# A change to a kernel

A Trainium2 kernel in raw Bass. Each change is traced through the code before it is run; then its result is given, and at the end why.

## The inputs

From the reference program:

~~~python
kernel_name = 'mk_audio_tower_d1_tok_audfeat1024_r4_b59509'
~~~

The reference program's inputs, by name, type and shape:

~~~text
x: float32 [64, 1, 750]
L0_tok_w1: float32 [32, 1, 15]
L0_tok_b1: float32 [32]
L0_tok_w2: float32 [64, 32, 7]
L0_tok_b2: float32 [64]
L0_tok_w3: float32 [256, 64, 9]
L0_tok_b3: float32 [256]
L0_tok_w4: float32 [256, 8, 3]
L0_tok_b4: float32 [256]
L0_tok_w5: float32 [256, 256, 1]
L0_tok_b5: float32 [256]
L0_tok_rope_freqs: float32 [8]
L0_tok_norm_w: float32 [256]
L0_attn_w_qkv: float32 [256, 3072]
L0_attn_w_out: float32 [1024, 256]
L0_attn_b_out: float32 [256]
L0_attn_ln_gamma: float32 [256]
L0_attn_ln_beta: float32 [256]
L0_ffn_Wg: float32 [256, 8]
L0_ffn_W1: float32 [8, 256, 512]
L0_ffn_W2: float32 [8, 512, 256]
~~~

## The kernel

This version passes the check below. Parts that the changes do not touch are left out, as marked.

~~~python
from contextlib import ExitStack
import concourse.bass as bass
from concourse import mybir
F32 = mybir.dt.float32
F32R = mybir.dt.float32r
BF16 = mybir.dt.bfloat16
ALU = mybir.AluOpType
ACT = mybir.ActivationFunctionType
AX = mybir.AxisListType
P = 128
CLIPS = 64
FRAMES = 5
DIM = 256
KC = DIM // P
HEADS, HEAD_DIM = 32, 32
INNER = HEADS * HEAD_DIM
HC = INNER // P
EXPERTS, HIDDEN = 8, 512
HK = HIDDEN // P
Q4 = 4
GROUP_CLIPS = 6
GT = GROUP_CLIPS * FRAMES
GROUPS = -(-CLIPS // GROUP_CLIPS)
STACKS = -(-GROUPS // Q4)
SLOTS = STACKS * P
TOK = GROUPS * GT
FULL_GROUPS = CLIPS // GROUP_CLIPS
REST_CLIPS = CLIPS - FULL_GROUPS * GROUP_CLIPS
C1, K1, S1, PAD1 = 32, 15, 8, 7
PER = 4
WINDOW = S1 * (PER - 1) + K1
WINDOW_ROWS = 64
L1 = 94
BLOCKS = 24
C2, K2, PAD2 = 64, 7, 3
L2 = 24
C3, K3, S3, PAD3 = 256, 9, 5, 4
PAIRS = (K3 + 1) // 2
H2_COLS = PAD3 + L2 + 1
BANK = 512
C1_STEP = BANK // CLIPS
C_PARTS = BLOCKS // C1_STEP
PAIR_COUNT = HC // 2
UNITS = STACKS * PAIR_COUNT
DEPTH = 3
SCOLS = 2 * GT
PROJ_BANK = 4
SHARED_PV = 3
OUT_BANK = (7, 3, 0)
TURN_BANK = (7, 7, 7)
UP_BANK = (1, 2, 3, 0)
WARM = (5, 3, 20, 4, 0, 0)
POOL_STORES = (1, 3, 5)
RAW_SLOTS, SPLIT_SLOTS = 4, 3
ECOLS = KC * HIDDEN + HK * DIM
PIECES = 4
PIECE = ECOLS // PIECES
SCALE = float(HEAD_DIM) ** -0.5
PI = 3.14159265358979
TWO_PI_HI, TWO_PI_MID, TWO_PI_LO = 6.28125, 1.9353071693331003e-03, 1.025271e-11
ROUNDER = 12582912.0
LN_EPS, RMS_EPS, ATT_EPS, TOP_EPS = 1e-5, 1e-8, 1e-6, 1e-8
COL_B1, COL_B2, COL_B3, COL_B4, COL_FRAME, COL_FREQ, COL_PHASE, COL_SIGN, SMALL = 0, 1, 2, 4, 6, 7, 39, 71, 103
ROW_NORM, ROW_BOUT, ROW_GAMMA, ROW_BETA, ROW_B5, ROWS = range(6)
def unit_of(u):
    s, p = divmod(u, PAIR_COUNT)
    return s, p, min(Q4, GROUPS - Q4 * s)
def pv_bank(u):
    return 0 if u < SHARED_PV or u == UNITS - 2 else PROJ_BANK
def build(nc, xw, small, w2, w3, w45, rows, consts, w_qkv, w_out, W1, W2, out):
    with ExitStack() as ctx:
        def sb(name, shape, dt=F32, life=ctx):
            return life.enter_context(nc.sbuf_tensor(name, shape, dt))
        def sem(name):
            return ctx.enter_context(nc.semaphore(name))
        with ExitStack() as conv:
            xw_s = sb("xw_s", [WINDOW_ROWS, P + BLOCKS * CLIPS], life=conv)
            w2_s = sb("w2_s", [P, 2, C2], life=conv)
            w3_s = sb("w3_s", [P, PAIRS, C3], life=conv)
            w45_s = sb("w45_s", [P, KC * 3 * P + KC * DIM], life=conv)
            h1 = sb("h1", [P, (BLOCKS + 1) * CLIPS], life=conv)
            h2 = sb("h2", [P, H2_COLS, CLIPS], life=conv)
            h3 = sb("h3", [P, KC, FRAMES + 2, CLIPS], life=conv)
            h4 = sb("h4", [P, KC, SLOTS], life=conv)
        raw = sb("raw", [P, RAW_SLOTS, ECOLS])
        w4_s = w45_s[:, 0:KC * 3 * P].rearrange("p (m j o) -> p m j o", m=KC, j=3)
        w5_s = w45_s[:, KC * 3 * P:].rearrange("p (k o) -> p k o", k=KC)
        sb("conv_rest", [P, 1280])
        with ExitStack() as early:
            qkv_raw = sb("qkv_raw", [P, KC, 3 * INNER], life=early)
        att_hi = sb("att_hi", [P, HC, SLOTS], F32R)
        att_lo = sb("att_lo", [P, HC, SLOTS], F32R)
        with ExitStack() as early:
            qkv_hi = sb("qkv_hi", [P, KC, 3 * INNER], F32R, life=early)
            qkv_lo = sb("qkv_lo", [P, KC, 3 * INNER], F32R, life=early)
        exp_hi = sb("exp_hi", [P, SPLIT_SLOTS, ECOLS], F32R)
        exp_lo = sb("exp_lo", [P, SPLIT_SLOTS, ECOLS], F32R)
        with ExitStack() as early:
            qT = sb("qT", [P, HC, TOK], life=early)
            kT = sb("kT", [P, HC, TOK], life=early)
            v_s = sb("v_s", [P, STACKS, INNER], life=early)
        hid_hi = sb("hid_hi", [P, 2 * HK, SLOTS], F32R)
        hid_lo = sb("hid_lo", [P, 2 * HK, SLOTS], F32R)
# ... lines 104 to 107 left out
        wout_lo = sb("wout_lo", [P, HC, DIM], F32R)
        small_s = sb("small_s", [P, SMALL])
        ones_s = sb("ones_s", [1, P])
        rows_s = sb("rows_s", [P, ROWS, DIM])
# ... lines 112 to 139 left out
        gate_lo = sb("gate_lo", [P, KC, EXPERTS], F32R)
        zeros = sb("zeros", [P, BANK], BF16)
        logit = sb("logit", [P, STACKS, EXPERTS])
        gmax = sb("gmax", [P, STACKS])
        gsum = sb("gsum", [P, STACKS])
        gprob = sb("gprob", [P, STACKS, 16])
        gtop = sb("gtop", [P, STACKS, 8])
        gfind = sb("gfind", [P, STACKS, 8])
        gleft = sb("gleft", [P, STACKS, 16])
        comb = sb("comb", [P, STACKS, EXPERTS])
        ps = ctx.enter_context(nc.psum_tensor("ps", [P, 8, BANK], F32))
        ld_x = [sem(f"ld_x{c}") for c in range(C_PARTS)]
        ld_small, ld_w2, ld_w3, ld_w45 = sem("ld_small"), sem("ld_w2"), sem("ld_w3"), sem("ld_w45")
        ld_rows, ld_consts = sem("ld_rows"), sem("ld_consts")
        ld_qkv = [sem(f"ld_qkv{i}") for i in range(6)]
        ld_raw = [sem(f"ld_raw{i}") for i in range(RAW_SLOTS)]
        pad_zero, end_zero = sem("pad_zero"), sem("end_zero")
        const_ready, prob_zero = sem("const_ready"), sem("prob_zero")
        conv1_mm, conv1_act = sem("conv1_mm"), sem("conv1_act")
        conv2_mm, conv2_act, conv2_up = sem("conv2_mm"), sem("conv2_act"), sem("conv2_up")
        conv3_mm, conv3_act = sem("conv3_mm"), sem("conv3_act")
        conv4_mm, conv4_act = sem("conv4_mm"), sem("conv4_act")
        conv5_mm, conv5_act = sem("conv5_mm"), sem("conv5_act")
        angle, sines, table_ready = sem("angle"), sem("sines"), sem("table_ready")
        gate_split, zeros_ready = sem("gate_split"), sem("zeros_ready")
        rope_part, rope_y = sem("rope_part"), sem("rope_y")
        squares, rstd_var = sem("squares"), sem("rstd_var")
        root = [sem(f"root{i}") for i in range(4)]
        stat_ready = [None] + [sem(f"stat_ready{i}") for i in range(1, 4)]
        mv_ready = [None] + [sem(f"mv_ready{i}") for i in range(1, 4)]
        h_ready = sem("h_ready")
        xn_ready, xT_mm, xT_high, xT_low = sem("xn_ready"), sem("xT_mm"), sem("xT_high"), sem("xT_low")
        raw_low_pool = sem("raw_low_pool")
        qkv_high, qkv_low, qkv_low_pool = sem("qkv_high"), sem("qkv_low"), sem("qkv_low_pool")
        proj_mm, proj_out = sem("proj_mm"), sem("proj_out")
# ... lines 175 to 184 left out
        def v(s, *halves):
            return ("project", [("v", s, half) for half in halves])
        def qk(p, first=0, end=4):
            return ("project", [(kind, hc) for hc in (2 * p, 2 * p + 1) for kind in "qk"][first:end])
        plan = [v(0, 0), ("turn 1", 1), v(0, 1), ("turn 1", 2), qk(0),
                ("scores", 0), qk(1),
# ... lines 191 to 205 left out
        def done_before(kind, step):
            return sum(what == kind for what, _ in plan[:plan.index(step)])
        piece_order = [4, 5, 0, 2, 1, 3]
        DVE_LOW = 4
        def piece_of(it):
            if it[0] == "v":
                return 4 + it[2]
            return (0 if it[0] == "q" else 2) + it[1] // 4
        split_after = {u: [] for u in range(UNITS)}
        for n in range(PIECES * (1 + SPLIT_SLOTS)):
            split_after[n if n < PIECES else PIECES + 1 + (n - PIECES) // 2].append(divmod(n, PIECES))
        def for_pool(j, piece):
            return 1 <= j <= SPLIT_SLOTS and piece % 2 == 1
        def low_count(j, pieces, of_pool):
            order = [divmod(n, PIECES) for n in range(PIECES * j + pieces)]
            return sum(for_pool(*it) == of_pool for it in order)
        def steps_of(u):
            at = plan.index(("scores", u))
            end = plan.index(("scores", u + 1)) if u + 1 < UNITS else len(plan)
            return plan[at + 1:end]
        def moving(x, kc, first=0, end=GROUPS):
            return x[:, kc, :].rearrange("p (g t) -> p g t", t=32)[:, first:end, 0:GT]
        def down_at(e, s):
            if e == EXPERTS - 1:
                return ps[:, (6, 7, 0)[s], 0:DIM]
            return ps[:, 4 + 2 * (e % 2) + s // 2, DIM * (s % 2):DIM * (s % 2) + DIM]
        def pads(x):
            g = x.rearrange("p n (g t) -> p n g t", t=32)
            return g[:, :, 0:GROUPS, GT:], g[:, :, GROUPS, :]
        def product(pe, dst, pairs, start=True):
            for i, ((w_hi, w_lo), (x_hi, x_lo)) in enumerate(pairs):
                pe.matmul(dst, w_hi, x_hi, start=(start and i == 0), stop=False)
                pe.matmul(dst, w_hi, x_lo, start=False, stop=False)
                last = pe.matmul(dst, w_lo, x_hi, start=False, stop=(i == len(pairs) - 1))
            return last
        def att_copy(dst, u):
            s, p, quads = unit_of(u)
            base = pv_bank(u)
            d = dst[:, 2 * p:2 * p + 2, P * s:P * (s + 1)].rearrange("p c (q i) -> p q c i", q=Q4)
            a = ps[:, base:base + Q4, 0:SCOLS].rearrange("p q (c t) -> p q c t", t=GT)
            return d[:, 0:quads, :, 0:GT], a[:, 0:quads]
# ... lines 247 to 249 left out
        def _(sp):
            for c in range(C_PARTS):
                a = slice(P + BANK * c if c else 0, P + BANK * (c + 1))
                sp.dma_start(xw_s[:, a], xw[:, a]).then_inc(ld_x[c], 16)
                if c == 0:
                    sp.dma_start(small_s[:], small).then_inc(ld_small, 16)
            sp.dma_start(w2_s[:], w2).then_inc(ld_w2, 16)
            sp.dma_start(w3_s[:], w3).then_inc(ld_w3, 16)
            qkv_v = w_qkv.rearrange("(k p) n -> p k n", p=P)
            def load_qkv(some):
                for i in some:
                    a = slice(BANK * i, BANK * (i + 1))
                    sp.dma_start(qkv_raw[:, :, a], qkv_v[:, :, a]).then_inc(ld_qkv[i], 16)
            load_qkv(piece_order[0:2])
            sp.dma_start(w45_s[:], w45).then_inc(ld_w45, 16)
            sp.dma_start(rows_s[:].rearrange("p a b -> p (a b)"), rows.broadcast_to([P, ROWS * DIM])).then_inc(ld_rows, 16)
            load_qkv(piece_order[2:6])
            sp.dma_start(consts_s[:], consts).then_inc(ld_consts, 16)
            sp.wait_ge(conv5_mm, STACKS)
            for j in range(EXPERTS + 1):
                slot = j % RAW_SLOTS
                if j >= RAW_SLOTS:
                    sp.wait_ge(raw_high, PIECES * (j - RAW_SLOTS + 1))
                    sp.wait_ge(raw_low, low_count(j - RAW_SLOTS, PIECES, False))
                    if j > RAW_SLOTS:
                        sp.wait_ge(raw_low_pool, low_count(j - RAW_SLOTS, PIECES, True))
                if j == 0:
                    sp.dma_start(raw[:, slot, :].rearrange("p (k d) -> p k d", k=HC),
                                 w_out.rearrange("(k p) d -> p k d", p=P)).then_inc(ld_raw[slot], 32)
                    continue
                e = j - 1
                sp.dma_start(raw[:, slot, 0:KC * HIDDEN].rearrange("p (k n) -> p k n", k=KC),
                             W1[e].rearrange("(k p) n -> p k n", p=P)).then_inc(ld_raw[slot], 16)
                sp.dma_start(raw[:, slot, KC * HIDDEN:].rearrange("p (k n) -> p k n", k=HK),
                             W2[e].rearrange("(k p) n -> p k n", p=P)).then_inc(ld_raw[slot], 16)
            for g in range(GROUPS):
                s, q = divmod(g, Q4)
                if g in POOL_STORES:
                    continue
                sp.wait_ge(mixed, STACKS * (EXPERTS - 1) + s + 1)
                n = min(GT, CLIPS * FRAMES - GT * g)
                sp.dma_start(out_rows[GT * g:GT * g + n, :], h[32 * q:32 * q + n, s, :]).then_inc(stored, 16)
            by_pool = len(POOL_STORES)
            sp.wait_ge(stored, 16 * (GROUPS - by_pool))
            sp.wait_ge(stored_pool, 16 * by_pool)
        @block.tensor
        def _(pe):
            def keep_warm(n, bank, columns=BANK):
                for _ in range(n):
                    pe.matmul(ps[:, bank, 0:columns], zeros[:, 0:P], zeros[:, 0:columns], start=True, stop=True)
            pe.wait_ge(zeros_ready, 1)
            keep_warm(WARM[0], 7)
            for c in range(C_PARTS):
                pe.wait_ge(ld_x[c], 16)
                pe.matmul(ps[:, c, :], xw_s[:, 0:P], xw_s[:, P + BANK * c:P + BANK * (c + 1)], start=True, stop=True)\
                  .then_inc(conv1_mm, 1)
            pe.wait_ge(ld_w2, 16)
            pe.wait_ge(pad_zero, 1)
            pe.wait_ge(end_zero, 1)
            for c in range(C_PARTS):
                pe.wait_ge(conv1_act, c + 1)
                for b in range(2):
                    at = (C1_STEP * c + b) * CLIPS
                    mm = pe.matmul(ps[0:C2, 3 + c, :], w2_s[:, b, :], h1[:, at:at + BANK], start=(b == 0), stop=(b == 1))
                mm.then_inc(conv2_mm, 1)
            keep_warm(WARM[1], 7)
            pe.wait_ge(ld_w3, 16)
            pe.wait_ge(pad_zero, 3)
            pe.wait_ge(conv2_act, C_PARTS)
            pe.wait_ge(conv2_up, C_PARTS)
            for m in range(KC):
                for j in range(PAIRS):
                    k = P if 2 * j + 1 < K3 else C2
                    x = h2[0:k, 2 * j:2 * j + S3 * (FRAMES - 1) + 1:S3, :]
                    mm = pe.matmul(ps[:, 6 + m, 0:FRAMES * CLIPS], w3_s[0:k, j, P * m:P * (m + 1)], x,
                                   start=(j == 0), stop=(j == PAIRS - 1))
                mm.then_inc(conv3_mm, 1)
            pe.wait_ge(ld_w45, 16)
            for m in range(KC):
                pe.wait_ge(conv3_act, m + 1)
                for j in range(3):
                    mm = pe.matmul(ps[:, m, 0:FRAMES * CLIPS], w4_s[:, m, j, :], h3[:, m, j:j + FRAMES, :],
                                   start=(j == 0), stop=(j == 2))
                mm.then_inc(conv4_mm, 1)
            pe.wait_ge(const_ready, 1)
            pe.wait_ge(ld_rows, 16)
            for s in range(STACKS):
                pe.matmul(ps[:, 2 + s, 0:DIM], ones_s[:], rows_s[0:1, ROW_B5, :], start=True, stop=False)
            pe.wait_ge(conv4_act, KC)
            for s in range(STACKS):
                for k in range(KC):
                    mm = pe.matmul(ps[:, 2 + s, 0:DIM], h4[:, k, P * s:P * (s + 1)], w5_s[:, k, :],
                                   start=False, stop=(k == KC - 1))
                mm.then_inc(conv5_mm, 1)
            def turn(n, s, bank):
                pe.wait_ge(xn_ready, STACKS * n + s + 1)
                for k in range(KC):
                    mm = pe.transpose(ps[:, bank, P * k:P * (k + 1)], xn[:, s, P * k:P * (k + 1)], ident_s)
                mm.then_inc(xT_mm, 1)
            def split_ready(n):
                pe.wait_ge(xT_high, n)
                pe.wait_ge(xT_low, n)
            def project(some):
                for it in some:
                    i = item_at[it]
                    piece = piece_order.index(piece_of(it)) + 1
                    pe.wait_ge(qkv_high, piece)
                    if piece <= DVE_LOW:
                        pe.wait_ge(qkv_low, piece)
                    else:
                        pe.wait_ge(qkv_low_pool, piece - DVE_LOW)
                    if i >= 4:
                        pe.wait_ge(proj_out, i - 3)
                    bank = PROJ_BANK + i % 4
                    if it[0] == "v":
                        _, s, half = it
                        at = 2 * INNER + half * BANK
                        mm = product(pe, ps[:, bank, :],
                                     [((xT_hi[:, k, P * s:P * (s + 1)], xT_lo[:, k, P * s:P * (s + 1)]),
                                       (qkv_hi[:, k, at:at + BANK], qkv_lo[:, k, at:at + BANK])) for k in range(KC)])
                    else:
                        at = (0 if it[0] == "q" else INNER) + it[1] * P
                        mm = product(pe, ps[:, bank, 0:TOK],
                                     [((qkv_hi[:, k, at:at + P], qkv_lo[:, k, at:at + P]),
                                       (moving(xT_hi, k), moving(xT_lo, k))) for k in range(KC)])
                    mm.then_inc(proj_mm, 1)
            def scores(u):
                s, p, quads = unit_of(u)
# ... lines 378 to 388 left out
                for hcl in range(2):
                    for q in range(quads):
                        g = Q4 * s + q
                        for b in range(Q4):
                            rows_ = slice(32 * b, 32 * b + 32)
                            mm = pe.matmul(ps[32 * q:32 * q + GT, b, GT * hcl:GT * (hcl + 1)],
                                           qT[rows_, 2 * p + hcl, GT * g:GT * (g + 1)],
                                           kT[rows_, 2 * p + hcl, GT * g:GT * (g + 1)],
                                           start=False, stop=True, skip_group_check=True)
                mm.then_inc(score_mm, 1)
            def pv(u):
                s, p, quads = unit_of(u)
# ... lines 401 to 411 left out
                else:
                    pe.wait_ge(att_high, u if u < UNITS - 2 else u - 1)
                    pe.wait_ge(att_low, u if u < UNITS - 2 else u - 1)
                base = pv_bank(u)
                for hcl in range(2):
                    for b in range(Q4):
                        head = 4 * (2 * p + hcl) + b
                        for q in range(quads):
                            mm = pe.matmul(ps[32 * b:32 * b + 32, base + q, GT * hcl:GT * (hcl + 1)],
                                           v_s[32 * q:32 * q + GT, s, 32 * head:32 * head + 32],
                                           probT[32 * q:32 * q + GT, u % DEPTH, 2 * b + hcl, 0:GT],
                                           start=True, stop=True)
                mm.then_inc(pv_mm, 1)
            def out_project(s):
                pe.wait_ge(att_high, PAIR_COUNT * (s + 1))
# ... lines 427 to 446 left out
            for what, arg in plan:
# ... lines 448 to 469 left out
                elif what == "warm":
                    pe.wait_ge(out_read, outs)
                    keep_warm(arg, 7)
            def up(e, first=0, end=GROUPS):
                pe.wait_ge(raw_high, PIECES * (e + 1) + PIECES // 2)
                pe.wait_ge(raw_low, low_count(e + 1, PIECES // 2, False))
# ... lines 476 to 478 left out
                for m in range(HK):
# ... lines 480 to 485 left out
                    for k in range(KC):
                        at = k * HIDDEN + P * m
                        x = [t[:, k, 32 * first:] if last else moving(t, k, first, end) for t in (xT_hi, xT_lo)]
                        pairs.append(((exp_hi[:, slot, at:at + P], exp_lo[:, slot, at:at + P]), x))
                    mm = product(pe, ps[:, UP_BANK[n % 4], GT * first:GT * first + P if last else GT * end], pairs)
                    if end == GROUPS:
                        mm.then_inc(up_mm, 1)
            def gate(s):
                a = slice(P * s, P * (s + 1))
                product(pe, ps[:, 6, EXPERTS * s:EXPERTS * (s + 1)],
                        [((xT_hi[:, k, a], xT_lo[:, k, a]), (gate_hi[:, k, :], gate_lo[:, k, :]))
                         for k in range(KC)]).then_inc(gate_mm, 1)
            def down(e):
# ... lines 499 to 506 left out
                for s in range(STACKS):
                    pairs = []
                    for k in range(HK):
                        at = KC * HIDDEN + k * DIM
                        n = HK * (e % 2) + k
                        pairs.append(((hid_hi[:, n, P * s:P * (s + 1)], hid_lo[:, n, P * s:P * (s + 1)]),
                                      (exp_hi[:, slot, at:at + DIM], exp_lo[:, slot, at:at + DIM])))
                    product(pe, down_at(e, s), pairs).then_inc(down_mm, 1)
            split_ready(STACKS + 2)
# ... lines 516 to 530 left out
                down(e)
        @block.scalar
        def _(act):
            b1 = small_s[:, COL_B1:COL_B1 + 1]
            act.wait_ge(ld_small, 16)
            for c in range(C_PARTS):
                act.wait_ge(conv1_mm, c + 1)
                at, n = (C1_STEP * c + 1) * CLIPS, BANK
                if c == C_PARTS - 1:
                    n = BANK - CLIPS
                    act.activation(h1[0:64, at + n:at + BANK], ps[0:64, c, n:BANK], ACT.Gelu, bias=b1[0:64, :])
                act.activation(h1[:, at:at + n], ps[:, c, 0:n], ACT.Gelu, bias=b1).then_inc(conv1_act, 1)
            act.wait_ge(pad_zero, 2)
            for c in range(C_PARTS):
                act.wait_ge(conv2_mm, c + 1)
                at = PAD3 + C1_STEP * c
                act.activation(h2[0:C2, at:at + C1_STEP, :].rearrange("p a b -> p (a b)"), ps[0:C2, 3 + c, :], ACT.Gelu,
                               bias=small_s[0:C2, COL_B2:COL_B2 + 1]).then_inc(conv2_act, 1)
            act.wait_ge(angle, 8)
            act.activation(table[:], ang[:, 5, :], ACT.Sin).then_inc(sines, 1)
            for m in range(KC):
                act.wait_ge(conv3_mm, m + 1)
                act.activation(h3[:, m, 1:1 + FRAMES, :].rearrange("p a b -> p (a b)"), ps[:, 6 + m, 0:FRAMES * CLIPS],
                               ACT.Gelu, bias=small_s[:, COL_B3 + m:COL_B3 + m + 1]).then_inc(conv3_act, 1)
            act.wait_ge(pad_zero, 4)
            for m in range(KC):
                act.wait_ge(conv4_mm, m + 1)
                bias = small_s[:, COL_B4 + m:COL_B4 + m + 1]
                src = ps[:, m, 0:FRAMES * CLIPS].rearrange("p (t b) -> p b t", t=FRAMES)
                dst = h4[:, m, :].rearrange("p (g i) -> p g i", i=32)
                full = FULL_GROUPS * GROUP_CLIPS
                act.activation(dst[:, 0:FULL_GROUPS, 0:GT].rearrange("p g (b t) -> p g b t", t=FRAMES),
                               src[:, 0:full, :].rearrange("p (g b) t -> p g b t", b=GROUP_CLIPS), ACT.Gelu, bias=bias)
                act.activation(dst[:, FULL_GROUPS, 0:REST_CLIPS * FRAMES].rearrange("p (b t) -> p b t", t=FRAMES),
                               src[:, full:CLIPS, :], ACT.Gelu, bias=bias).then_inc(conv4_act, 1)
            for s in range(STACKS):
                act.wait_ge(conv5_mm, s + 1)
                act.activation(x5[:, s, :], ps[:, 2 + s, 0:DIM], ACT.Gelu).then_inc(conv5_act, 1)
            for s in range(STACKS):
                act.wait_ge(rope_y, s + 1)
                act.activation(xn[:, s, :], ropa[:, s, :], ACT.Square, accum_out=ssq[:, s:s + 1]).then_inc(squares, 1)
            def turned(n, s, bank):
                act.wait_ge(xT_mm, STACKS * n + s + 1)
                src = ps[:, bank, 0:KC * P].rearrange("p (k i) -> p k i", k=KC)
                act.activation(xT_hi[:, :, P * s:P * (s + 1)], src, ACT.Copy).then_inc(xT_high, 1)
            def copy_out(some):
                for it in some:
                    i = item_at[it]
                    act.wait_ge(proj_mm, i + 1)
                    bank = PROJ_BANK + i % 4
                    if it[0] == "v":
                        dst, src = v_s[:, it[1], BANK * it[2]:BANK * (it[2] + 1)], ps[:, bank, :]
                    else:
                        dst, src = (qT if it[0] == "q" else kT)[:, it[1], :], ps[:, bank, 0:TOK]
                    act.activation(dst, src, ACT.Copy).then_inc(proj_out, 1)
            def exponentials(u):
                act.wait_ge(s_shift, u + 1)
                e = prob[:, u % DEPTH, :, 0:GT]
                act.activation(e, e, ACT.Exp, scale=SCALE).then_inc(s_exp, 1)
            def attended(u):
                act.wait_ge(pv_mm, u + 1)
                if u == 0:
                    act.wait_ge(att_zero, 1)
                dst, src = att_copy(att_hi, u)
                act.activation(dst, src, ACT.Copy).then_inc(att_high, 1)
            def split(j, piece):
                act.wait_ge(ld_raw[j % RAW_SLOTS], 32 * (j // RAW_SLOTS + 1))
                if j >= 1:
                    if j <= SPLIT_SLOTS:
                        act.wait_ge(proj_mm, len(items))
                    else:
                        act.wait_ge(down_mm, STACKS * (j - SPLIT_SLOTS))
                a = slice(PIECE * piece, PIECE * (piece + 1))
                dst = wout_hi[:].rearrange("p k d -> p (k d)") if j == 0 else exp_hi[:, (j - 1) % SPLIT_SLOTS, :]
                act.activation(dst[:, a], raw[:, j % RAW_SLOTS, a], ACT.Copy).then_inc(raw_high, 1)
            def follow(steps):
                for what, arg in steps:
                    if what == "project":
                        copy_out(arg)
                    elif what == "turn 1":
                        turned(0, arg, arg)
                    elif what == "pv":
                        attended(arg)
                    elif what == "turn 2":
                        turned(1, arg, TURN_BANK[arg])
# ... lines 616 to 623 left out
            for e in range(EXPERTS):
                for m in range(HK):
                    n = HK * e + m
                    act.wait_ge(up_mm, n + 1)
                    if n >= 2:
                        act.wait_ge(sq_done, n - 1)
                        act.wait_ge(hid_high, n - 1)
                    ahead = TOK if e else 2 * Q4 * GT
                    if e == 0:
                        act.activation(relu[:, n % 2, ahead:].rearrange("p (g t) -> p g t", t=GT),
# ... lines 634 to 638 left out
                        act.wait_ge(down_mm, STACKS * (e - 1))
                    if n == 0:
                        act.wait_ge(pad_zero, 5)
                    dst = hid_hi[:, n % (2 * HK), :].rearrange("p (g t) -> p g t", t=32)[:, 0:GROUPS, 0:GT]
                    act.activation(dst, relu[:, n % 2, :].rearrange("p (g t) -> p g t", t=GT), ACT.Square)\
                       .then_inc(hid_high, 1)
                if e == 0:
                    act.wait_ge(g_step, 3)
                    act.activation(logit[:], logit[:], ACT.Exp).then_inc(g_exp, 1)
                if e >= 1 and e + 3 <= EXPERTS:
                    for piece in range(PIECES):
                        split(e + 3, piece)
        @block.gpsimd
        def _(pool):
            pool.memset(h1[:, 0:CLIPS], 0.0).then_inc(pad_zero, 1)
            pool.memset(h2[:, 0:PAD3, :], 0.0)
            pool.memset(h2[:, PAD3 + L2 - 1:, :], 0.0).then_inc(pad_zero, 1)
            pool.memset(h3[:, :, 0:FRAMES + 2:FRAMES + 1, :], 0.0).then_inc(pad_zero, 1)
            pool.memset(h4[:], 0.0).then_inc(pad_zero, 1)
            pool.memset(ones_s[:], 1.0).then_inc(const_ready, 1)
            pool.memset(power[:], -0.5)
            pool.memset(gprob[:], -1.0)
            pool.memset(gfind[:], -1.0)
            pool.memset(prob[:], 0.0).then_inc(prob_zero, 1)
            for n, i in list(enumerate(piece_order))[DVE_LOW:]:
                a = slice(BANK * i, BANK * (i + 1))
                pool.wait_ge(qkv_high, n + 1)
                pool.tensor_tensor(qkv_lo[:, :, a], qkv_raw[:, :, a], qkv_hi[:, :, a].bitcast(F32), ALU.subtract)\
                    .then_inc(qkv_low_pool, 1)
            n_root = [0]
            def inverse_root(kind, s, src, scale, eps):
                pool.tensor_scalar(var[:, kind, s:s + 1], src, scale, eps, ALU.mult, ALU.add).then_inc(rstd_var, 1)
                n_root[0] += 1
                pool.wait_ge(rstd_var, n_root[0])
                pool.tensor_tensor(rstd[:, kind, s:s + 1], var[:, kind, s:s + 1], power[:, 0:1], ALU.pow)\
                    .then_inc(root[kind], 1)
            def rms_root(s):
                pool.wait_ge(squares, s + 1)
                inverse_root(0, s, ssq[:, s:s + 1], 1.0 / DIM, RMS_EPS)
            def ln_root(kind, s):
                pool.wait_ge(mv_ready[kind], s + 1)
                inverse_root(kind, s, mv[:, kind - 1, s, 1:2], 1.0, ATT_EPS if kind == 2 else LN_EPS)
            rms_root(0)
            rms_root(1)
# ... lines 683 to 688 left out
            pool.tensor_copy(maskk_s[:], maskk_f).then_inc(const_ready, 1)
            pool.wait_ge(qkv_low, DVE_LOW)
            pool.wait_ge(qkv_low_pool, len(piece_order) - DVE_LOW)
            for x in (att_hi, att_lo):
                for pad in pads(x[:].bitcast(F32)):
# ... lines 694 to 697 left out
            def normed(u):
                pool.wait_ge(s_inv, u + 1)
                e = prob[:, u % DEPTH, :, 0:GT]
                pool.tensor_tensor(e, e, ssum[:, u % DEPTH, :, None].broadcast_to([P, Q4 * 2, GT]), ALU.mult)\
                    .then_inc(s_norm, 1)
            def split(j, piece):
                a = slice(PIECE * piece, PIECE * (piece + 1))
                slot = (j - 1) % SPLIT_SLOTS
                pool.wait_ge(raw_high, PIECES * j + piece + 1)
                pool.tensor_tensor(exp_lo[:, slot, a], raw[:, j % RAW_SLOTS, a], exp_hi[:, slot, a].bitcast(F32),
                                   ALU.subtract).then_inc(raw_low_pool, 1)
            for u in range(UNITS):
# ... lines 710 to 714 left out
                for what, arg in steps_of(u):
# ... lines 716 to 721 left out
                    elif what == "clear":
                        pool.wait_ge(pv_mm, UNITS)
                        for x in (hid_hi, hid_lo):
                            for pad in pads(x[:].bitcast(F32)):
                                ms = pool.memset(pad, 0.0)
                        ms.then_inc(pad_zero, 1)
            ln_root(2, 2)
            ln_root(3, 2)
# ... lines 730 to 734 left out
            for g in range(GROUPS):
                s, q = divmod(g, Q4)
                if g in POOL_STORES:
                    pool.wait_ge(mixed, STACKS * (EXPERTS - 1) + s + 1)
                    n = min(GT, CLIPS * FRAMES - GT * g)
                    pool.dma_start(out_rows[GT * g:GT * g + n, :], h[32 * q:32 * q + n, s, :]).then_inc(stored_pool, 16)
        @block.vector
        def _(dve):
            dve.memset(zeros[:], 0.0).then_inc(zeros_ready, 1)
            dve.memset(h1[64:P, BLOCKS * CLIPS:], 0.0).then_inc(end_zero, 1)
            dve.wait_ge(ld_small, 16)
            phase = small_s[:, COL_PHASE:COL_PHASE + 32]
            n_angle = [0]
            def angle_step(ins):
                n_angle[0] += 1
                ins.then_inc(angle, 1)
                dve.wait_ge(angle, n_angle[0])
            angle_step(dve.tensor_scalar(ang[:, 0, :], small_s[:, COL_FREQ:COL_FREQ + 32], small_s[:, COL_FRAME:COL_FRAME + 1], None, ALU.mult))
            angle_step(dve.tensor_tensor(ang[:, 1, :], ang[:, 0, :], phase, ALU.add))
            angle_step(dve.tensor_scalar(ang[:, 2, :], ang[:, 1, :], 1.0 / (2 * PI), ROUNDER, ALU.mult, ALU.add))
            angle_step(dve.tensor_scalar(ang[:, 2, :], ang[:, 2, :], ROUNDER, None, ALU.subtract))
            angle_step(dve.scalar_tensor_tensor(out=ang[:, 3, :], in0=ang[:, 2, :], scalar=-TWO_PI_HI, in1=ang[:, 0, :],
                                                op0=ALU.mult, op1=ALU.add))
            angle_step(dve.scalar_tensor_tensor(out=ang[:, 4, :], in0=ang[:, 2, :], scalar=-TWO_PI_MID, in1=ang[:, 3, :],
                                                op0=ALU.mult, op1=ALU.add))
            angle_step(dve.tensor_tensor(ang[:, 3, :], ang[:, 4, :], phase, ALU.add))
            angle_step(dve.tensor_scalar(ang[:, 5, :], ang[:, 3, :], 3.1415925, -3.1415925, ALU.min, ALU.max))
            def round_qkv(n):
                a = slice(BANK * piece_order[n], BANK * (piece_order[n] + 1))
                dve.wait_ge(ld_qkv[piece_order[n]], 16)
                dve.tensor_copy(qkv_hi[:, :, a], qkv_raw[:, :, a]).then_inc(qkv_high, 1)
            def rest_qkv(n):
                a = slice(BANK * piece_order[n], BANK * (piece_order[n] + 1))
                dve.wait_ge(qkv_high, n + 1)
                dve.tensor_tensor(qkv_lo[:, :, a], qkv_raw[:, :, a], qkv_hi[:, :, a].bitcast(F32), ALU.subtract)\
                   .then_inc(qkv_low, 1)
            def up_half(c):
                dve.wait_ge(conv2_act, c + 1)
                at = PAD3 + C1_STEP * c
                dve.tensor_copy(h2[C2:P, at - 1:at - 1 + C1_STEP, :], h2[0:C2, at:at + C1_STEP, :]).then_inc(conv2_up, 1)
            dve.wait_ge(pad_zero, 2)
            round_qkv(0)
            up_half(0)
            rest_qkv(0)
            up_half(1)
            round_qkv(1)
            up_half(2)
            rest_qkv(1)
            for n in (2, 3):
                round_qkv(n)
                rest_qkv(n)
            dve.wait_ge(sines, 1)
            dve.tensor_tensor(table[:], table[:], small_s[:, COL_SIGN:COL_SIGN + 32], ALU.mult).then_inc(table_ready, 1)
            for n in (4, 5):
                round_qkv(n)
            cos_b, sin_b = (table[:, None, i:i + 16].broadcast_to([P, 16, 16]) for i in (0, 16))
            dve.wait_ge(table_ready, 1)
            def rope_products(s):
                dve.wait_ge(conv5_act, s + 1)
                x, a, b = (t[:, s, :].rearrange("p (h d) -> p h d", d=16) for t in (x5, ropa, ropb))
                dve.tensor_tensor(a, x, cos_b, ALU.mult).then_inc(rope_part, 1)
                for i in range(2):
                    dve.tensor_tensor(b[:, :, i::2], x[:, :, 1 - i::2], sin_b[:, :, i::2], ALU.mult).then_inc(rope_part, 1)
            def rope_sum(s):
                dve.wait_ge(rope_part, 3 * (s + 1))
                dve.tensor_tensor(ropa[:, s, :], ropa[:, s, :], ropb[:, s, :], ALU.add).then_inc(rope_y, 1)
            def rms(s):
                dve.wait_ge(rope_y, s + 1)
                dve.wait_ge(root[0], s + 1)
                dve.scalar_tensor_tensor(out=h[:, s, :], in0=ropa[:, s, :], scalar=rstd[:, 0, s:s + 1],
                                         in1=rows_s[:, ROW_NORM, :], op0=ALU.mult, op1=ALU.mult).then_inc(h_ready, 1)
            def moments(kind, s, src, ready, count):
                dve.wait_ge(ready, count)
                dve.bn_stats(stats[:, s, :], src[:, s, :]).then_inc(stat_ready[kind], 1)
                dve.wait_ge(stat_ready[kind], s + 1)
                dve.bn_aggr(mv[:, kind - 1, s, :], stats[:, s, :]).then_inc(mv_ready[kind], 1)
            def normalize(kind, s):
                dve.wait_ge(root[kind], s + 1)
                dve.wait_ge(mv_ready[kind], s + 1)
                dve.tensor_scalar(xn[:, s, :], h[:, s, :], mv[:, kind - 1, s, 0:1], rstd[:, kind, s:s + 1],
                                  ALU.subtract, ALU.mult).then_inc(xn_ready, 1)
            def turned(n, s, bank):
                dve.wait_ge(xT_high, STACKS * n + s + 1)
                a = slice(P * s, P * (s + 1))
                src = ps[:, bank, 0:KC * P].rearrange("p (k i) -> p k i", k=KC)
                dve.tensor_tensor(xT_lo[:, :, a], src, xT_hi[:, :, a].bitcast(F32), ALU.subtract).then_inc(xT_low, 1)
# ... lines 821 to 841 left out
            def top(u):
                dve.wait_ge(score_mm, u + 1)
                src = ps[:, 0:Q4, 0:SCOLS].rearrange("p b (c t) -> p b c t", t=GT)
                dve.tensor_reduce(smax[:, u % DEPTH].rearrange("p (b c) -> p b c", b=Q4), src, AX.X, ALU.max).then_inc(s_max, 1)
            def shift(u):
                dve.wait_ge(s_max, u + 1)
                if u == 0:
                    dve.wait_ge(prob_zero, 1)
                if u >= DEPTH:
                    dve.wait_ge(s_turn, u - DEPTH + 1)
                src = ps[:, 0:Q4, 0:SCOLS].rearrange("p b (c t) -> p b c t", t=GT)
                m = smax[:, u % DEPTH].rearrange("p (b c) -> p b c", b=Q4)
                dst = prob[:, u % DEPTH].rearrange("p (b c) t -> p b c t", b=Q4)[:, :, :, 0:GT]
                dve.tensor_tensor(dst, src, m[:, :, :, None].broadcast_to([P, Q4, 2, GT]), ALU.subtract).then_inc(s_shift, 1)
            def sums(u):
                dve.wait_ge(s_exp, u + 1)
                dve.tensor_reduce(ssum[:, u % DEPTH], prob[:, u % DEPTH, :, 0:GT], AX.X, ALU.add).then_inc(s_sum, 1)
            def inverse(u):
                dve.wait_ge(s_sum, u + 1)
                dve.reciprocal(ssum[:, u % DEPTH], ssum[:, u % DEPTH]).then_inc(s_inv, 1)
            def turn_probs(u):
                dve.wait_ge(s_norm, u + 1)
                if u >= DEPTH:
                    dve.wait_ge(pv_mm, u - DEPTH + 1)
                dve.transpose(probT[:, u % DEPTH].rearrange("p c t -> p (c t)"),
                              prob[:, u % DEPTH].rearrange("p c t -> p (c t)")).then_inc(s_turn, 1)
            def attended(u):
                dve.wait_ge(att_high, u + 1)
                (dst, src), (hi, _) = att_copy(att_lo, u), att_copy(att_hi, u)
                dve.tensor_tensor(dst, src, hi.bitcast(F32), ALU.subtract).then_inc(att_low, 1)
            def split(j, piece):
                dve.wait_ge(raw_high, PIECES * j + piece + 1)
                a = slice(PIECE * piece, PIECE * (piece + 1))
                if j == 0:
                    dst, hi = wout_lo[:].rearrange("p k d -> p (k d)"), wout_hi[:].rearrange("p k d -> p (k d)")
                else:
                    dst, hi = exp_lo[:, (j - 1) % SPLIT_SLOTS, :], exp_hi[:, (j - 1) % SPLIT_SLOTS, :]
                dve.tensor_tensor(dst[:, a], raw[:, j % RAW_SLOTS, a], hi[:, a].bitcast(F32), ALU.subtract)\
                   .then_inc(raw_low, 1)
            def centred(s):
                out_s = ps[:, OUT_BANK[s], 0:DIM]
                dve.wait_ge(out_mm, s + 1)
                dve.bn_stats(stats[:, s, :], out_s).then_inc(stat_ready[2], 1)
                dve.wait_ge(stat_ready[2], s + 1)
                dve.bn_aggr(mv[:, 1, s, :], stats[:, s, :]).then_inc(mv_ready[2], 1)
                dve.wait_ge(mv_ready[2], s + 1)
                dve.scalar_tensor_tensor(out=ropa[:, s, :], in0=out_s, scalar=mv[:, 1, s, 0:1],
                                         in1=rows_s[:, ROW_GAMMA, :], op0=ALU.subtract, op1=ALU.mult).then_inc(out_read, 1)
            def residual(s):
                dve.wait_ge(out_read, s + 1)
                dve.wait_ge(root[2], s + 1)
                dve.wait_ge(hb_ready, s + 1)
                dve.scalar_tensor_tensor(out=h[:, s, :], in0=ropa[:, s, :], scalar=rstd[:, 2, s:s + 1],
                                         in1=hb[:, s, :], op0=ALU.mult, op1=ALU.add).then_inc(h_ready, 1)
                moments(3, s, h, h_ready, STACKS + s + 1)
# ... lines 897 to 927 left out
                def step(ins):
                    n_gate[0] += 1
                    ins.then_inc(g_step, 1)
                    dve.wait_ge(g_step, n_gate[0])
                def wide(x):
                    return x[:, :, None].broadcast_to([P, STACKS, EXPERTS])
# ... lines 934 to 953 left out
            def low_parts(e):
                for m in range(HK):
                    n = HK * e + m
                    dve.wait_ge(sq_done, n + 1)
                    dve.wait_ge(hid_high, n + 1)
                    if n == 0:
                        dve.wait_ge(pad_zero, 5)
                    hi, lo = (x[:, n % (2 * HK), :].rearrange("p (g t) -> p g t", t=32)[:, 0:GROUPS, 0:GT]
                              for x in (hid_hi, hid_lo))
                    dve.tensor_tensor(lo, sq[:, n % 2, :].rearrange("p (g t) -> p g t", t=GT), hi.bitcast(F32),
                                      ALU.subtract).then_inc(hid_low, 1)
            def mix(e):
                for s in range(STACKS):
                    dve.wait_ge(down_mm, STACKS * e + (s if e == EXPERTS - 1 else max(s, 1)) + 1)
                    if e:
                        dve.wait_ge(mixed, STACKS * (e - 1) + s + 1)
                    dve.scalar_tensor_tensor(out=h[:, s, :], in0=down_at(e, s), scalar=comb[:, s, e:e + 1], in1=h[:, s, :],
                                             op0=ALU.mult, op1=ALU.add).then_inc(mixed, 1)
# ... lines 972 to 981 left out
_OUT = ((CLIPS, FRAMES, DIM), "float32")
def kernel(**inputs):
    import numpy as np
    import concourse.bacc as bacc
    from concourse.bass_utils import run_bass_kernel_spmd
    a = {k: np.ascontiguousarray(v) for k, v in inputs.items()}
    f = np.float32
    arrays = {}
    x = a["x"][:, 0, :]
    padded = np.zeros((CLIPS, PER * S1 * (BLOCKS - 1) + WINDOW + PAD1), f)
    padded[:, PAD1:PAD1 + x.shape[1]] = x
    windows = np.stack([padded[:, PER * S1 * w:PER * S1 * w + WINDOW].T for w in range(BLOCKS)], 1)
    w = np.zeros((WINDOW, PER, C1), f)
    for i in range(PER):
        w[S1 * i:S1 * i + K1, i, :] = a["L0_tok_w1"][:, 0, :].T
    arrays["xw"] = np.zeros((WINDOW_ROWS, P + BLOCKS * CLIPS), f)
    arrays["xw"][:WINDOW] = np.concatenate([w.reshape(WINDOW, P), windows.reshape(WINDOW, BLOCKS * CLIPS)], 1)
    slot = np.arange(P)
    small = np.zeros((P, SMALL), f)
    small[:, COL_FRAME] = slot % 32 % FRAMES
    small[:, COL_PHASE:COL_PHASE + 16] = PI / 2
    small[:, COL_SIGN:COL_SIGN + 32] = np.concatenate([np.ones(16, f), np.tile(np.array([-1.0, 1.0], f), 8)])
    mask_q, mask_k = np.zeros((P, P), f), np.zeros((P, SCOLS), f)
    for b in range(Q4):
        for c in range(GROUP_CLIPS):
            mask_q[32 * b + c] = (slot % 32 < GT) & (slot % 32 // FRAMES == c)
            mask_k[32 * b + c] = np.where(np.arange(SCOLS) % GT // FRAMES == c, 0.0, -2.0 ** 100)
    small[:, COL_B1] = np.tile(a["L0_tok_b1"], PER)
    small[:C2, COL_B2] = a["L0_tok_b2"]
    small[:, COL_B3:COL_B3 + 2] = a["L0_tok_b3"].reshape(KC, P).T
    small[:, COL_B4:COL_B4 + 2] = a["L0_tok_b4"].reshape(KC, P).T
    small[:, COL_FREQ:COL_FREQ + 32] = np.tile(np.repeat(a["L0_tok_rope_freqs"], 2), 2)
    arrays["small"] = small
    w = np.zeros((2, PER, C1, C2), f)
    for j in range(K2):
        at = PER - PAD2 + j
        w[at // PER, at % PER] = a["L0_tok_w2"][:, :, j].T
    arrays["w2"] = w.reshape(2, P, C2).transpose(1, 0, 2)
    w = np.zeros((2 * PAIRS, C2, C3), f)
    w[:K3] = a["L0_tok_w3"].transpose(2, 1, 0)
    arrays["w3"] = w.reshape(PAIRS, P, C3).transpose(1, 0, 2)
    w = np.zeros((P, KC, 3, P), f)
    per_group = a["L0_tok_w4"].shape[1]
    for o in range(DIM):
        first = o % P // per_group * per_group
        w[first:first + per_group, o // P, :, o % P] = a["L0_tok_w4"][o]
    w5 = a["L0_tok_w5"][:, :, 0].T.reshape(KC, P, DIM).transpose(1, 0, 2)
    arrays["w45"] = np.concatenate([w.reshape(P, -1), w5.reshape(P, -1)], 1)
    arrays["rows"] = np.concatenate([a[k] for k in ("L0_tok_norm_w", "L0_attn_b_out", "L0_attn_ln_gamma",
                                                    "L0_attn_ln_beta", "L0_tok_b5")]).reshape(1, ROWS * DIM)
    gate = a["L0_ffn_Wg"].reshape(KC, P, EXPERTS).transpose(1, 0, 2).reshape(P, -1)
    arrays["consts"] = np.concatenate([np.eye(P, dtype=f), mask_q, mask_k, gate], 1)
    arrays["w_qkv"] = a["L0_attn_w_qkv"]
    arrays["w_out"] = a["L0_attn_w_out"]
    arrays["W1"] = a["L0_ffn_W1"]
    arrays["W2"] = a["L0_ffn_W2"]
    nc = bacc.Bacc("TRN2", target_bir_lowering=False, num_devices=1)
    sent, args = {}, []
    for name, value in arrays.items():
        sent[f"in_{name}"] = np.ascontiguousarray(value)
        args.append(nc.dram_tensor(f"in_{name}", value.shape, mybir.dt.from_np(value.dtype), kind="ExternalInput").ap())
    out = nc.dram_tensor("out_tokens", _OUT[0], mybir.dt.from_np(np.dtype(_OUT[1])), kind="ExternalOutput").ap()
# ... lines 1044 to 1046 left out
~~~

## The check

Each version is built for the chip and then run in the instruction-level simulator with its race detector on. The run must end, and the outputs must be finite and agree with the reference within bounds. A version can fail by a data race, a semaphore race, a deadlock, NaN or inf, wrong values, a read of memory that it has not written, or a refusal by the build. The simulator fills memory that was never written with NaN and refuses most reads of bytes that still belong to an earlier tile.

## Change 1, to the kernel above

~~~diff
--- before.py
+++ after.py
@@ -29,14 +29,14 @@
 C1, K1, S1, PAD1 = 32, 15, 8, 7
 PER = 4
 WINDOW = S1 * (PER - 1) + K1
-WINDOW_ROWS = 64
 L1 = 94
 BLOCKS = 24
 C2, K2, PAD2 = 64, 7, 3
 L2 = 24
 C3, K3, S3, PAD3 = 256, 9, 5, 4
 PAIRS = (K3 + 1) // 2
-H2_COLS = PAD3 + L2 + 1
+H2_COLS = (PAD3 + L2) // 2 + 1
+PARITIES = 2
 BANK = 512
 C1_STEP = BANK // CLIPS
 C_PARTS = BLOCKS // C1_STEP
@@ -74,9 +74,9 @@
         def sem(name):
             return ctx.enter_context(nc.semaphore(name))
         with ExitStack() as conv:
-            xw_s = sb("xw_s", [WINDOW_ROWS, P + BLOCKS * CLIPS], life=conv)
-            w2_s = sb("w2_s", [P, 2, C2], life=conv)
-            w3_s = sb("w3_s", [P, PAIRS, C3], life=conv)
+            xw_s = sb("xw_s", [WINDOW, P + BLOCKS * CLIPS], life=conv)
+            w2_s = sb("w2_s", [P, 3, P], life=conv)
+            w3_s = sb("w3_s", [P, PARITIES, PAIRS, C3], life=conv)
             w45_s = sb("w45_s", [P, KC * 3 * P + KC * DIM], life=conv)
             h1 = sb("h1", [P, (BLOCKS + 1) * CLIPS], life=conv)
             h2 = sb("h2", [P, H2_COLS, CLIPS], life=conv)
@@ -156,7 +156,7 @@
         pad_zero, end_zero = sem("pad_zero"), sem("end_zero")
         const_ready, prob_zero = sem("const_ready"), sem("prob_zero")
         conv1_mm, conv1_act = sem("conv1_mm"), sem("conv1_act")
-        conv2_mm, conv2_act, conv2_up = sem("conv2_mm"), sem("conv2_act"), sem("conv2_up")
+        conv2_mm, conv2_act = sem("conv2_mm"), sem("conv2_act")
         conv3_mm, conv3_act = sem("conv3_mm"), sem("conv3_act")
         conv4_mm, conv4_act = sem("conv4_mm"), sem("conv4_act")
         conv5_mm, conv5_act = sem("conv5_mm"), sem("conv5_act")
@@ -306,23 +306,28 @@
             pe.wait_ge(ld_w2, 16)
             pe.wait_ge(pad_zero, 1)
             pe.wait_ge(end_zero, 1)
+            h1_blocks = h1[:].rearrange("p (w b) -> p w b", b=CLIPS)
             for c in range(C_PARTS):
                 pe.wait_ge(conv1_act, c + 1)
-                for b in range(2):
-                    at = (C1_STEP * c + b) * CLIPS
-                    mm = pe.matmul(ps[0:C2, 3 + c, :], w2_s[:, b, :], h1[:, at:at + BANK], start=(b == 0), stop=(b == 1))
+                for b in range(3):
+                    at = C1_STEP * c + b
+                    mm = pe.matmul(ps[:, 3 + c, 0:BANK // 2], w2_s[:, b, :], h1_blocks[:, at:at + C1_STEP - 1:2, :],
+                                   start=(b == 0), stop=(b == 2))
                 mm.then_inc(conv2_mm, 1)
             keep_warm(WARM[1], 7)
             pe.wait_ge(ld_w3, 16)
             pe.wait_ge(pad_zero, 3)
             pe.wait_ge(conv2_act, C_PARTS)
-            pe.wait_ge(conv2_up, C_PARTS)
             for m in range(KC):
-                for j in range(PAIRS):
-                    k = P if 2 * j + 1 < K3 else C2
-                    x = h2[0:k, 2 * j:2 * j + S3 * (FRAMES - 1) + 1:S3, :]
-                    mm = pe.matmul(ps[:, 6 + m, 0:FRAMES * CLIPS], w3_s[0:k, j, P * m:P * (m + 1)], x,
-                                   start=(j == 0), stop=(j == PAIRS - 1))
+                dst = ps[:, 6 + m, 0:FRAMES * CLIPS].rearrange("p (t b) -> p t b", b=CLIPS)
+                for odd in range(PARITIES):
+                    for j in range(PAIRS):
+                        rows_ = slice(0, C2) if (odd, j) == (0, PAIRS - 1) else slice(C2, P) if (odd, j) == (1, 0) else slice(0, P)
+                        first = S3 * odd // 2 + j
+                        frames = FRAMES // 2 + 1 - odd
+                        mm = pe.matmul(dst[:, odd::2, :], w3_s[rows_, odd, j, P * m:P * (m + 1)],
+                                       h2[rows_, first:first + S3 * (frames - 1) + 1:S3, :],
+                                       start=(j == 0), stop=(j == PAIRS - 1))
                 mm.then_inc(conv3_mm, 1)
             pe.wait_ge(ld_w45, 16)
             for m in range(KC):
@@ -543,9 +548,9 @@
             act.wait_ge(pad_zero, 2)
             for c in range(C_PARTS):
                 act.wait_ge(conv2_mm, c + 1)
-                at = PAD3 + C1_STEP * c
-                act.activation(h2[0:C2, at:at + C1_STEP, :].rearrange("p a b -> p (a b)"), ps[0:C2, 3 + c, :], ACT.Gelu,
-                               bias=small_s[0:C2, COL_B2:COL_B2 + 1]).then_inc(conv2_act, 1)
+                at = (PAD3 + C1_STEP * c) // 2
+                act.activation(h2[:, at:at + C1_STEP // 2, :].rearrange("p a b -> p (a b)"), ps[:, 3 + c, 0:BANK // 2],
+                               ACT.Gelu, bias=small_s[:, COL_B2:COL_B2 + 1]).then_inc(conv2_act, 1)
             act.wait_ge(angle, 8)
             act.activation(table[:], ang[:, 5, :], ACT.Sin).then_inc(sines, 1)
             for m in range(KC):
@@ -651,8 +656,8 @@
         @block.gpsimd
         def _(pool):
             pool.memset(h1[:, 0:CLIPS], 0.0).then_inc(pad_zero, 1)
-            pool.memset(h2[:, 0:PAD3, :], 0.0)
-            pool.memset(h2[:, PAD3 + L2 - 1:, :], 0.0).then_inc(pad_zero, 1)
+            pool.memset(h2[:, 0:PAD3 // 2, :], 0.0)
+            pool.memset(h2[:, H2_COLS - 1:, :], 0.0).then_inc(pad_zero, 1)
             pool.memset(h3[:, :, 0:FRAMES + 2:FRAMES + 1, :], 0.0).then_inc(pad_zero, 1)
             pool.memset(h4[:], 0.0).then_inc(pad_zero, 1)
             pool.memset(ones_s[:], 1.0).then_inc(const_ready, 1)
@@ -768,19 +773,7 @@
                 dve.wait_ge(qkv_high, n + 1)
                 dve.tensor_tensor(qkv_lo[:, :, a], qkv_raw[:, :, a], qkv_hi[:, :, a].bitcast(F32), ALU.subtract)\
                    .then_inc(qkv_low, 1)
-            def up_half(c):
-                dve.wait_ge(conv2_act, c + 1)
-                at = PAD3 + C1_STEP * c
-                dve.tensor_copy(h2[C2:P, at - 1:at - 1 + C1_STEP, :], h2[0:C2, at:at + C1_STEP, :]).then_inc(conv2_up, 1)
-            dve.wait_ge(pad_zero, 2)
-            round_qkv(0)
-            up_half(0)
-            rest_qkv(0)
-            up_half(1)
-            round_qkv(1)
-            up_half(2)
-            rest_qkv(1)
-            for n in (2, 3):
+            for n in range(DVE_LOW):
                 round_qkv(n)
                 rest_qkv(n)
             dve.wait_ge(sines, 1)
@@ -994,8 +987,7 @@
     w = np.zeros((WINDOW, PER, C1), f)
     for i in range(PER):
         w[S1 * i:S1 * i + K1, i, :] = a["L0_tok_w1"][:, 0, :].T
-    arrays["xw"] = np.zeros((WINDOW_ROWS, P + BLOCKS * CLIPS), f)
-    arrays["xw"][:WINDOW] = np.concatenate([w.reshape(WINDOW, P), windows.reshape(WINDOW, BLOCKS * CLIPS)], 1)
+    arrays["xw"] = np.concatenate([w.reshape(WINDOW, P), windows.reshape(WINDOW, BLOCKS * CLIPS)], 1)
     slot = np.arange(P)
     small = np.zeros((P, SMALL), f)
     small[:, COL_FRAME] = slot % 32 % FRAMES
@@ -1007,19 +999,21 @@
             mask_q[32 * b + c] = (slot % 32 < GT) & (slot % 32 // FRAMES == c)
             mask_k[32 * b + c] = np.where(np.arange(SCOLS) % GT // FRAMES == c, 0.0, -2.0 ** 100)
     small[:, COL_B1] = np.tile(a["L0_tok_b1"], PER)
-    small[:C2, COL_B2] = a["L0_tok_b2"]
+    small[:, COL_B2] = np.tile(a["L0_tok_b2"], 2)
     small[:, COL_B3:COL_B3 + 2] = a["L0_tok_b3"].reshape(KC, P).T
     small[:, COL_B4:COL_B4 + 2] = a["L0_tok_b4"].reshape(KC, P).T
     small[:, COL_FREQ:COL_FREQ + 32] = np.tile(np.repeat(a["L0_tok_rope_freqs"], 2), 2)
     arrays["small"] = small
-    w = np.zeros((2, PER, C1, C2), f)
-    for j in range(K2):
-        at = PER - PAD2 + j
-        w[at // PER, at % PER] = a["L0_tok_w2"][:, :, j].T
-    arrays["w2"] = w.reshape(2, P, C2).transpose(1, 0, 2)
-    w = np.zeros((2 * PAIRS, C2, C3), f)
-    w[:K3] = a["L0_tok_w3"].transpose(2, 1, 0)
-    arrays["w3"] = w.reshape(PAIRS, P, C3).transpose(1, 0, 2)
+    w = np.zeros((3, PER, C1, 2, C2), f)
+    for second in range(2):
+        for j in range(K2):
+            at = PER * (1 + second) - PAD2 + j
+            w[at // PER, at % PER, :, second] = a["L0_tok_w2"][:, :, j].T
+    arrays["w2"] = w.reshape(3, P, P).transpose(1, 0, 2)
+    w = np.zeros((PARITIES, 2 * PAIRS, C2, C3), f)
+    for odd in range(PARITIES):
+        w[odd, odd:odd + K3] = a["L0_tok_w3"].transpose(2, 1, 0)
+    arrays["w3"] = w.reshape(PARITIES, PAIRS, P, C3).transpose(2, 0, 1, 3)
     w = np.zeros((P, KC, 3, P), f)
     per_group = a["L0_tok_w4"].shape[1]
     for o in range(DIM):
~~~

### Trace

**1. The hunks in order.**
- Constants: `WINDOW_ROWS` is removed, `H2_COLS` goes from 29 to (4+24)//2+1 = 15, and `PARITIES` = 2 is new.
- Buffers: `xw_s` has 39 partitions instead of 64. `w2_s` is [128,3,128] instead of [128,2,64]. `w3_s` is [128,2,5,256] instead of [128,5,256]. `h2` shrinks through `H2_COLS`.
- Semaphore `conv2_up` is removed.
- PE: conv2 has three matmuls per part into banks 3 to 5, columns 0:256, on all partitions. Conv3 has two parities of five matmuls into bank 6+m.
- ScalarE: the conv2 Gelu writes all partitions of `h2`, four columns per part.
- Pool: the `h2` pad memsets change.
- DVE: `up_half` and its `pad_zero` wait go, and the four qkv pieces run in one loop.
- Host: the layouts of `xw`, `COL_B2`, `w2` and `w3` change.

**2. Conv1 operands.** WINDOW = 8·3+15 = 39. The array `xw` is 39 × 1664 and `xw_s` matches it. `xw_s[:, 0:P]` and the moving slice both start at partition 0 with K = 39. The dropped rows were zero. This closes.

**3. Conv2 indices.** `h1` has 25 blocks, block 0 being the pad. Part c, tap block b, reads blocks 8c+b, +2, +4 and +6.
- c=0, b=0 reads 0,2,4,6. c=1, b=1 reads 9,11,13,15. c=2, b=2 reads 18,20,22,24, and 24 is the last block.
- The highest block of part c is 8c+8, which `conv1_act` c+1 covers. Block 0 comes from `pad_zero` 1, and the upper half of block 24 from `end_zero`.
- Host taps: for `second`=0, at runs 1 to 7; for `second`=1, at runs 5 to 11, so b reaches 2.

The output is 4·64 = 256 columns, half a bank. The indices are right.

**4. `h2` layout.** The Gelu writes columns (4+8c)//2 onward: 2..5, 6..9, 10..13. The memsets cover 0..1 and 14. All 15 columns have a writer on all 128 partitions. The lower half holds even padded positions and the upper half odd ones. The bias is tiled twice. PE waits `pad_zero` 3 and `conv2_act` 3 before reading, so the lost `conv2_up` wait leaves no gap.

**5. Conv3 indices.** Even frames 0,2,4 start at positions 0,10,20, which are columns 0,5,10. At j=4 the slice is 4:15:5, giving 4,9,14, in bounds. Odd frames 1,3 start at positions 5 and 15, the upper halves of columns 2 and 7, and `S3 * odd // 2` = 2. The weights are shifted by one, so at j=0 only the upper half has a tap. At j=4 the columns are 6 and 11. The destination counts are 3 and 2, matching `frames`. The values are right.

**6. Conv3 accumulation flags.** The odd group's `start=True` clears the bits of the bank after the even group has finished. The Trainium skill's PSUM page says that bits are cleared, not data, so frames 0,2,4 survive.

**7. Conv3 row tiles.** Does any neighbour share a bank from another row tile? The even group's last matmul uses rows 0:64, and the next instruction, (odd, j) = (1, 0), uses rows 64:128. Both write bank 6+m, all quadrants, with no wait between them. The same PSUM page says that different row tiles may not access one bank at the same time and that software must synchronise them. `scores` and `pv` give each row tile its own bank; this pair does not. This is a possible bank conflict and stays open as a second suspicion.

**8. SBUF space under the shared region.** The `conv` buffers are released after their declaration, and `raw` plus `conv_rest` take the same addresses. `qkv_raw` comes next. Does the cover still match? Bytes per partition before the change:
- xw_s 1664·4 = 6656
- w2_s 128·4 = 512
- w3_s 1280·4 = 5120
- w45_s (768+512)·4 = 5120
- h1 1600·4 = 6400
- h2 29·64·4 = 7424
- h3 2·7·64·4 = 3584
- h4: GROUPS = 11, STACKS = 3, SLOTS = 384, so 2·384·4 = 3072

The sum is 37888. The cover: ECOLS = 2·512+4·256 = 2048, so `raw` is 4·2048·4 = 32768, and `sb("conv_rest", [P, 1280])` is 5120. That sum is 37888 too, an exact match, so `conv_rest` exists to keep `qkv_raw` clear of the conv buffers.

**9. The same sum after the change.** w2_s is 384·4 = 1536, w3_s is 2560·4 = 10240, and h2 is 15·64·4 = 3840. The sum is 6656+1536+10240+5120+6400+3840+3584+3072 = 40448, which is 2560 above the cover. Fewer partitions in `xw_s` save nothing per partition. No hunk touches `conv_rest`. Relative to the region's start, `h4` lies at 37376..40448 while `qkv_raw` still starts at 37888. The last 2560 bytes of `h4` are the first 2560 bytes of `qkv_raw`: k=0, columns 0..639, which is all of piece 0 and 128 columns of piece 1.

**10. Are the two uses of those bytes ordered?** Writers and readers through `h4`: `pool.memset(h4[:], 0.0).then_inc(pad_zero, 1)`, then the conv4 Gelus, then the conv5 matmuls. Through `qkv_raw`: SP's `load_qkv(piece_order[2:6])` brings pieces 0, 2, 1, 3 and waits for nothing before `sp.wait_ge(conv5_mm, STACKS)`, which comes later. The DVE `round_qkv(2)` waits only `ld_qkv[0]`.
- The Pool memset waits for no load, and the load of piece 0 waits for no `pad_zero`. Two writes to the same bytes are unordered.
- The ScalarE Gelu into `h4` waits `pad_zero` 4 and `conv4_mm`, neither of which follows `ld_qkv[0]` or `qkv_high`. It is unordered against both the DMA and the DVE reads in `round_qkv(2)` and `rest_qkv(2)`.
- PE reads `h4` for conv5 while the load of piece 0 may already have replaced it.

No line closes this. Wrong q weights or a wrong conv5 input would follow as values, but the unordered access is met first.

**11. DVE without `up_half`.** The loop does round 0, rest 0, and so on to 3. `rest_qkv(n)` waits `qkv_high` n+1 and `qkv_low` still reaches 4, the count that Pool and PE wait for. The dropped `pad_zero` wait guarded only `h2`. No deadlock arises.

**12. Weighing.** The arithmetic of the new convolutions holds. The overlap of `h4` with `qkv_raw` is certain from the sizes and is unordered on every schedule, between the Pool memset or the conv4 Gelu and the SP load. The row-tile pair in bank 6+m is a second fault, of the same class. The forecast is a data race, with wrong values as the distant alternative.

Verdict before the run: it fails with a data race (chance of passing: 3 in 100).

### Result

The version failed with a data race.

~~~text
RaceCondition: Single-core race (core 0)
WRITE(qkv_raw) without proper synchronization with prior op WRITE(h4) which is Pool instruction #9, but this WRITE is only synchronized with Pool instructions through #4. The current op is SDMA packets on HWDGE queue of SP (qSPDynamicHW) engines 0,1,2,3,4,5,6,7,8,9,10,11,12,13,14,15 (#10 on engine 0).
Prior Instruction I-2452 :  PL Memset out=[dt.float32@h4_set:[[768, 128], [1, 768]]] mode=Const constant=0  update:S[pad_zero]++1
Current Instruction I-62 :  SP DMACopy out=[dt.float32@qkv_raw_set:[[6144, 128], [3072, 2], [1, 512]]] in=[dt.float32@in_w_qkv_set:[[3072, 128], [393216, 2], [1, 512]]] queue=qSPDynamicHW mode=Copy oob_is_err=True cce_op=AluOpType.bypass single_packet=False ant_dge_precooked=True  update:S[ld_qkv0]+=16
~~~

## Trying a fix

Step 9 found it: I-2452 is the Pool memset of `h4`, I-62 the piece-0 load signalling `ld_qkv0`, unordered over the shared 2560 bytes. `conv_rest` must reach 1920 floats, keeping both early. Step 7's row-tile pair is mended too: full rows meet zero weights.

~~~diff
--- before.py
+++ after.py
@@ -86,5 +86,5 @@
         w4_s = w45_s[:, 0:KC * 3 * P].rearrange("p (m j o) -> p m j o", m=KC, j=3)
         w5_s = w45_s[:, KC * 3 * P:].rearrange("p (k o) -> p k o", k=KC)
-        sb("conv_rest", [P, 1280])
+        sb("conv_rest", [P, 1920])
         with ExitStack() as early:
             qkv_raw = sb("qkv_raw", [P, KC, 3 * INNER], life=early)
@@ -323,9 +323,8 @@
                 for odd in range(PARITIES):
                     for j in range(PAIRS):
-                        rows_ = slice(0, C2) if (odd, j) == (0, PAIRS - 1) else slice(C2, P) if (odd, j) == (1, 0) else slice(0, P)
                         first = S3 * odd // 2 + j
                         frames = FRAMES // 2 + 1 - odd
-                        mm = pe.matmul(dst[:, odd::2, :], w3_s[rows_, odd, j, P * m:P * (m + 1)],
-                                       h2[rows_, first:first + S3 * (frames - 1) + 1:S3, :],
+                        mm = pe.matmul(dst[:, odd::2, :], w3_s[:, odd, j, P * m:P * (m + 1)],
+                                       h2[:, first:first + S3 * (frames - 1) + 1:S3, :],
                                        start=(j == 0), stop=(j == PAIRS - 1))
                 mm.then_inc(conv3_mm, 1)
~~~

The cover becomes 32768 + 7680 = 40448 bytes, the exact conv total, so `qkv_raw` starts where `h4` ends. The full-row matmuls read only loaded weights and written `h2` columns; the added products are zero. Every later buffer moves up by 2560 bytes per partition, and left-out declarations hide whether the total still fits. That space total is the main risk; a hidden second race is less likely. Chance of passing: 88 in 100.

The patched version passed the check.

The run confirms that the shared bytes are gone with `conv_rest` at 1920 floats, and that the space total, a guess over left-out lines, fits. The patch cures the fault and adds no wait; it was not run on a chip. It costs 2560 bytes per partition and gives up the half-row operands of two matmuls per `m`. The run does not show whether the check needs the full-row hunk, since the two hunks were tested only together.

The try gives the piece-0 load all 2560 shared bytes. That load writes 2048 of them, the 512 columns of k=0, and the load of piece 1 writes the other 512 bytes.

## Why change 1 failed

The rule is in the allocation order: `raw` and `conv_rest` stand over the released `conv` buffers and must reach their end before `qkv_raw` starts, unless waits order every use of the bytes that the two then share. Before the change the exact cover protected the memset and the load, which had no wait between them then either.

A chip would be exposed too: the addresses coincide, and the Trainium skill's page "Trainium Architecture — The Big Picture" says that engines run in parallel and synchronise only through semaphores. SP waits on no semaphore between the memset and the load. Which bytes would come out wrong is not run.

The trace in hindsight. The forecast before the first run was right, and steps 8 to 10 decided it. One detail of step 9 is false: the shared bytes are not all of piece 0. They hold its k=0 half and the first 128 columns of k=0 of piece 1; the k=1 half of piece 0 starts 12288 bytes into `qkv_raw` and is not shared.

Step 7's second suspicion is not settled by these results. The failing version has `slice(0, C2)` followed by `slice(C2, P)` into one bank, against the PSUM page's row-tile rule. The race detector stopped at the other fault first, and the patched version no longer has the pair, since all of its conv3 matmuls read 128 rows. Whether the checker would report the old pair is not run.

To carry over. When a change resizes buffers whose released space is covered by later allocations and a hand-sized filler, add up both sides in bytes per partition. If the cover falls short, look for waits between the uses of each old buffer and of each later buffer past the filler that now share bytes.
